# A change to a kernel

A Trainium2 kernel in Tile. Each change is traced through the code before it is run; then its result is given, and at the end why.

## The inputs

The reference program's inputs, by name, type and shape:

~~~text
x: float32 [4, 512, 256]
ctx_2048: float32 [4, 1024, 512]
mask_S_fk1: float32 [512]
mask_S_fk0: float32 [512]
L0_xattn_Wq: float32 [256, 1024]
L0_xattn_Wk: float32 [512, 1024]
L0_xattn_Wv: float32 [512, 1024]
L0_xattn_Wo: float32 [1024, 256]
L0_xattn_bo: float32 [256]
L0_xattn_token_indices_A: int32 [2]
L0_xattn_token_indices_B: int32 [2]
L1_xattn_wq: float32 [256, 256]
L1_xattn_wk: float32 [512, 64]
L1_xattn_wv: float32 [512, 64]
L1_xattn_wo: float32 [256, 256]
L1_xattn_norm_w: float32 [256]
L2_xattn_Wq: float32 [256, 1024]
L2_xattn_Wk: float32 [512, 1024]
L2_xattn_Wv: float32 [512, 1024]
L2_xattn_Wo: float32 [1024, 256]
L2_xattn_bo: float32 [256]
L2_xattn_token_indices_A: int32 [2]
L2_xattn_token_indices_B: int32 [2]
L3_xattn_Wq: float32 [256, 1024]
L3_xattn_Wk: float32 [512, 1024]
L3_xattn_Wv: float32 [512, 1024]
L3_xattn_Wo: float32 [1024, 256]
L3_xattn_bo: float32 [256]
L3_xattn_token_indices_A: int32 [2]
L3_xattn_token_indices_B: int32 [2]
~~~

## The kernel

This version passes the check below. Parts that the changes do not touch are left out, as marked.

~~~python
from contextlib import ExitStack
import concourse.bass as bass
import concourse.tile as tile
from concourse import mybir
from concourse.masks import make_identity
from concourse._compat import with_exitstack
FP = mybir.dt.float32
BF = mybir.dt.bfloat16
I32 = mybir.dt.int32
AF = mybir.ActivationFunctionType
ALU = mybir.AluOpType
AX = mybir.AxisListType
PSUM = bass.MemoryType.PSUM
P = 128
B, S, C = 4, 512, 256
T, CT = 1024, 512
NI = S // P
NT = T // P
KC = C // P
KT = CT // P
EPS = 1e-5
SUPPRESS = 20.0
class Group:
    def __init__(self, **kw):
        self.__dict__.update(kw)
        self.masked = self.l != 1
        self.rows = [slice(64 * j, 64 * (j + 1)) for j in range(2)]
        self.name = f"{self.l}_{self.b}_{self.u}"
def units(b):
    out = []
    for l in range(4):
        for u in range(8):
            out.append(
                Group(l=l, b=b, u=u, p=u, r=u // 2, h=u % 2, first=u == 0, last=u == 7)
            )
    return out
MASKED_TURNS = (
# ... lines 38 to 40 left out
GROUPED_TURNS = (
# ... lines 42 to 44 left out
def order():
    streams = [units(0) + units(2), units(1) + units(3)]
    steps = []
    for turns in zip(MASKED_TURNS, GROUPED_TURNS):
        steps.append([None if s == "." else streams[int(s)].pop(0) for s in turns])
        assert all(g is None or g.masked == (n == 0) for n, g in enumerate(steps[-1]))
    assert not any(streams)
    return steps
@with_exitstack
def kernel_body(ctx: ExitStack, tc: tile.TileContext, a: dict, out: bass.AP):
    nc = tc.nc
    def pool(name, **kw):
        return ctx.enter_context(tc.tile_pool(name=name, bufs=1, **kw))
    sb = pool("sb")
    ps = pool("ps", space=PSUM)
    def t_(shape, tag, name, bufs=1, dtype=FP):
        return sb.tile(shape, dtype, tag=tag, name=name, bufs=bufs)
    ps_all = ps.tile([P, 8, S], FP, tag="ps", name="ps")
    given_back = dict.fromkeys(range(8), 0)
    returns = [0]
    class Place:
        def __init__(self, width=2, beside=None):
            free = given_back
            if width == 2:
                at = min(
                    (n for n in range(0, 8, 2) if n in free and n + 1 in free),
                    key=lambda n: max(free[n], free[n + 1]),
                )
            else:
                at = min(free, key=lambda n: free[n] + (2 if n ^ 1 in free else 0))
                if beside and beside.banks[0] ^ 1 in free:
                    at = beside.banks[0] ^ 1
            self.banks = range(at, at + width)
            for n in self.banks:
                del free[n]
            self.ap = ps_all[:, at : at + width, :].rearrange("p n q -> p (n q)")
        def back(self):
            returns[0] += 1
            for n in self.banks:
                given_back[n] = returns[0]
    st_all = t_([P, 15, 2 * S], "st", "st")
    ACC, TOP = 12, 14
    def st_slot(n):
        return st_all[:, n, :]
    def ring(n):
        return st_slot(n % 12)
    ctx.enter_context(tc.manual_schedule())
    ident = t_([P, P], "ident", "ident")
    make_identity(nc, ident)
# ... lines 94 to 104 left out
    )
    nc.vector.tensor_scalar(row16[:, 1:2], row16[:, 0:1], -1.0, None, ALU.mult)
    def one_row(j):
        t = ident[:, j : j + 1]
        return t
# ... lines 110 to 119 left out
    aug_q = t_([P, S], "aug_q", "aug_q", dtype=BF)
    aug_k = {}
    MASKED = (0, 2, 3)
    NX = 4 * len(MASKED)
    FAR = 4.0 * T
    rank = t_([P, NX], "rank", "rank")
    key_rows = {}
    def order_keys():
# ... lines 128 to 140 left out
        nc.tensor.matmul(tok_all, lhsT=ones, rhs=tok_f, start=True, stop=True)
        def room(n, k=NX):
            return st_slot(ACC)[:, n * 256 : n * 256 + k]
        def square(n):
            return room(n, NX * NX).rearrange("p (j i) -> p j i", i=NX)
        def of_j(t):
            return t.rearrange("p (j o) -> p j o", o=1).to_broadcast([P, NX, NX])
        def of_i(t):
            return t.rearrange("p (o i) -> p o i", o=1).to_broadcast([P, NX, NX])
        tok, valid, first, far = (t_([P, NX], n, n) for n in ("tok", "valid", "first", "far"))
        pos, key = t_([P, NT], "pos", "pos"), t_([P, NT], "key", "key")
        col, some = t_([P, 1], "col", "col"), t_([P, 4], "some", "some")
        before = square(0)
# ... lines 154 to 185 left out
        nc.vector.reduce_sum(key, beyond, axis=AX.X)
# ... lines 187 to 201 left out
        def st_tile(name, shape, _n=[9]):
            _n[0] += 1
            return st_slot(_n[0] // 2)[:, _n[0] % 2 * S :][:, 0 : shape[1]]
# ... lines 205 to 225 left out
    def make_keys():
        key = st_slot(ACC + 1)[:, 0:P]
# ... lines 228 to 230 left out
        for i, l in enumerate(MASKED):
# ... lines 232 to 239 left out
            nc.vector.tensor_scalar(at[0], at[0], part[:, 3:4], None, ALU.mult)
            aug_k[l] = t_([P, P], f"aug_k{l}", f"aug_k{l}", dtype=BF)
            nc.vector.scalar_tensor_tensor(
                aug_k[l], at[1], part[:, 4:5], at[0], ALU.mult, ALU.add
            )
    columns = {}
    def load_column(name):
        t = t_([P, KC], "col" + name, "col" + name)
        nc.sync.dma_start(out=t, in_=a[name].rearrange("(k p) -> p k", p=P))
        columns[name] = t
# ... lines 250 to 252 left out
    def new_state(l, b):
        x_at[l, b] = x_free.pop(0)
        xs[l, b] = x_all[:, x_at[l, b]]
        return xs[l, b]
    def drop_state(l, b):
        x_free.append(x_at[l, b])
    A11, A12, S3, A22, S1, S2, S4 = range(7)
    def of_context(b, i):
        return ctx_t[b][:, 2 * i : 2 * i + 2, :]
    def on_pool(out_, one, other, op):
        nc.gpsimd.tensor_tensor(out_, one, other, op)
    def combine_context(b):
        x = lambda i: of_context(b, i)
        on_pool(x(S1), x(S3), x(A22), ALU.add)
        on_pool(x(S2), x(S1), x(A11), ALU.subtract)
        on_pool(x(S4), x(A12), x(S2), ALU.subtract)
    def combine_context_last(b):
        on_pool(of_context(b, S3), of_context(b, S3), of_context(b, A11), ALU.subtract)
    def load_parts(b, first):
        at_slot = [-1]
        def raw_tile(name, shape):
            if not first:
                return t_(list(shape), "stage", name)
            at_slot[0] += 1
            return st_slot(at_slot[0]).rearrange("p (i c) -> p i c", i=shape[1])
        def part_x():
            raw = raw_tile(f"xraw{b}", (P, NI, C))
            nc.sync.dma_start(out=raw, in_=a["x"][b].rearrange("(i p) c -> p i c", p=P))
            def rest():
                x = new_state(0, b)
                w = Place()
                m = w.ap
                for kc in range(KC):
                    for i in range(NI):
                        nc.tensor.transpose(
                            m[:, kc * S + i * P : kc * S + (i + 1) * P],
                            raw[:, i, kc * P : (kc + 1) * P], ident,
                        )
                return lambda: (nc.scalar.copy(x, m.rearrange("p (k q) -> p k q", q=S)), w.back())
            return rest
        def part_ctx(n):
# ... lines 294 to 296 left out
            for i in range(2):
                nc.gpsimd.indirect_dma_start(
                    out=raw[:, i, :], out_offset=None,
                    in_=a["ctx_2048"].rearrange("b t c -> (b t) c"),
                    in_offset=bass.IndirectOffsetOnAxis(
                        ap=key_rows[b][:, 2 * n + i : 2 * n + i + 1], axis=0
                    ),
                )
            def rest():
                w = Place()
                m = w.ap
                for k in range(KT):
                    for i in range(2):
                        nc.tensor.transpose(
                            m[:, (2 * k + i) * P : (2 * k + i + 1) * P],
                            raw[:, i, k * P : (k + 1) * P], ident,
                        )
                def evacuate():
                    half, at = n // 2, 2 * P * (n % 2)
                    nc.scalar.copy(
                        ctx_t[b][:, 4 * half : 4 * half + 4, at : at + 2 * P],
                        m.rearrange("p (k q) -> p k q", q=2 * P),
                    )
                    w.back()
                    if n == 3:
                        combine_context(b)
                        if not first:
                            combine_context_last(b)
                return evacuate
            return rest
        context = [lambda n=n: part_ctx(n) for n in range(4)]
        return [part_x] + context if first else context + [part_x]
    def w_tile(g, n, kk, bufs):
        return t_([P, kk, P], f"w{n}", f"w{n}_{g.name}", bufs=bufs)
    def load_grouped_kv(g, n):
        w = w_tile(g, "1", KT, 1)
        nc.gpsimd.memset(w, 0.0)
        for k in range(KT):
            nc.sync.dma_start(
                out=w[:, k, :].rearrange("p (g d) -> p g d", d=32)[:, :, 0:16],
                in_=a[f"L1_xattn_w{n}"][k * P : (k + 1) * P, :].rearrange("p (g d) -> p g d", d=16),
            )
        return w
    def load_pair(kind, q, w=None):
        g = masked[2 * q]
        if w is None:
            w = t_([P, KT, 2 * P], "w2", f"w{kind}_{g.name}")
        nc.sync.dma_start(
            out=w,
            in_=a[f"L{g.l}_xattn_W{kind}"][:, g.p * P : (g.p + 2) * P].rearrange("(k p) c -> p k c", p=P),
        )
        weights[kind, q] = w
    weights = {}
    def combine_weights(kind, q):
        w = weights[kind, q]
        t = t_([P, 3, 2, P], "t2", f"t{kind}_{masked[2 * q].name}")
        b11, b12, b21, b22 = (
            w[:, 2 * i : 2 * i + 2, j * P : (j + 1) * P] for i in range(2) for j in range(2)
        )
        t3, t2, t4 = (t[:, i] for i in range(3))
        on_pool(t3, b12, b22, ALU.subtract)
        on_pool(b12, b12, b11, ALU.subtract)
        on_pool(t2, b22, b12, ALU.subtract)
        on_pool(t4, b21, t2, ALU.subtract)
        weights[kind, q] = [b11, b12, b21, b22, t2, t3, t4]
# ... lines 362 to 378 left out
    def load_o(g):
        if g.masked or g.h == 1:
            g.wo = t_([P, C], "wo", f"wo_{g.name}", bufs=3)
        if g.masked:
            nc.sync.dma_start(out=g.wo, in_=a[f"L{g.l}_xattn_Wo"][g.p * P : (g.p + 1) * P, :])
        elif g.h == 1:
            nc.gpsimd.memset(g.wo, 0.0)
            for i in range(4):
                at = 64 * i + 16 * g.r
                nc.sync.dma_start(out=g.wo[32 * i : 32 * i + 16, :], in_=a["L1_xattn_wo"][at : at + 16, :])
    gq = {}
    def k_plain(g, n, w, b, j):
        if n == 0:
            g.kt = t_([P, T], "kt", f"kt_{g.name}", bufs=2)
        place = Place(1)
        m = place.ap
        for k in range(KT):
            nc.tensor.matmul(
                m, lhsT=w[:, k, j * P : (j + 1) * P], rhs=ctx_t[b][:, 4 * n + k, :],
                start=(k == 0), stop=(k == KT - 1),
            )
        return lambda: (nc.scalar.copy(g.kt[:, n * 512 : (n + 1) * 512], m), place.back())
    def pair_products(kind, q):
        pair_of = masked[2 * q : 2 * q + 2]
        b = pair_of[0].b
        b11, t1, b21, b22, t2, t3, t4 = weights[kind, q]
        u2, u3 = (t_([P, S], n, f"{n}_{kind}_{pair_of[0].name}") for n in ("u2", "u3"))
        def to(j, half):
            g = pair_of[j]
            return (g.kt if kind == "k" else g.vt)[:, half * S : (half + 1) * S]
        def product(i, w, out_, then):
            place = Place(1)
            m = place.ap
            x = of_context(b, i)
            if kind == "k":
                for k in range(2):
                    nc.tensor.matmul(m, lhsT=w[:, k, :], rhs=x[:, k, :], start=k == 0, stop=k == 1)
            else:
                for t in range(4):
                    cols = slice(t * P, (t + 1) * P)
                    for k in range(2):
                        nc.tensor.matmul(
                            m[:, cols], lhsT=x[:, k, cols], rhs=w[:, k, :], start=k == 0, stop=k == 1
                        )
            def done():
                nc.scalar.copy(out_, m)
                place.back()
                then()
            return done
        def add(one, other):
            on_pool(one, one, other, ALU.add)
        def p1():
            for j, g in enumerate(pair_of):
                if kind == "k":
                    g.kt = t_([P, T], "kt", f"kt_{g.name}", bufs=2)
                else:
                    g.v = t_([P, NT, P], "v", f"v_{g.name}", bufs=2)
                    g.vt = g.v.rearrange("p t q -> p (t q)")
            return product(A11, b11, u2, lambda: None)
        def p2():
            return product(A12, b21, to(0, 0), lambda: add(to(0, 0), u2))
        def p6():
            return product(S2, t2, to(1, 0), lambda: add(u2, to(1, 0)))
        def p7():
            return product(S3, t3, u3, lambda: add(u3, u2))
        def p4():
            return product(A22, t4, to(0, 1), lambda: add(to(0, 1), u3))
        def p5():
            return product(
                S1, t1, to(1, 1), lambda: (add(u2, to(1, 1)), add(to(1, 1), u3))
            )
        def p3():
            return product(S4, b22, to(1, 0), lambda: add(to(1, 0), u2))
        return [(1.75, p) for p in (p1, p2, p6, p7, p4, p5, p3)]
    def grouped_terms(half, part):
        blocks = ((A11,), (A12,)) if half == 0 else ((A11, S3), (A22,))
        return [(2 * x + k, 2 * part + k) for x in blocks[part] for k in range(2)]
# ... lines 456 to 463 left out
        for half in range(2):
# ... lines 465 to 478 left out
    def v_begin(g, n):
        if n == 0:
            g.v = t_([P, NT, P], "v1", f"v_{g.name}")
        g.v_place = Place(1)
        v_quarter(g, n, 0)
    def v_quarter(g, n, half):
        m = g.v_place.ap
        terms = grouped_terms(n, 0) + grouped_terms(n, 1)
        for t in range(2 * half, 2 * half + 2):
            for i, (x, k) in enumerate(terms):
                nc.tensor.matmul(
                    m[:, t * P : (t + 1) * P],
                    lhsT=ctx_t[g.b][:, x, t * P : (t + 1) * P], rhs=g.wv[:, k, :],
                    start=(i == 0), stop=(i == len(terms) - 1),
                )
# ... lines 494 to 497 left out
        def evacuate():
            nc.scalar.copy(g.v[:, 4 * n : 4 * n + 4, :], m.rearrange("p (t q) -> p t q", q=P))
            w.back()
            if not g.masked:
                v = g.v.rearrange("p t (g d) -> p t g d", d=32)
                nc.scalar.copy(
                    v[:, 4 * n : 4 * n + 4, :, 16:17],
                    ones[:, 0:16].rearrange("p (t g o) -> p t g o", t=4, o=1),
                )
        return evacuate
    def project_q(g):
# ... lines 509 to 516 left out
        for k in range(KC):
            nc.tensor.matmul(m, lhsT=g.wq[:, k, :], rhs=x[:, k, :], start=(k == 0), stop=(k == KC - 1))
        if g.masked and g.last:
            drop_state(g.l, g.b)
        def evacuate():
            if g.masked:
                nc.scalar.mul(g.qt, m, 0.125)
            else:
                for h in range(2):
                    here, there = (slice(64 * i, 64 * (i + 1)) for i in (h, 1 - h))
                    nc.scalar.mul(g.qts[h][here, :], m[here, :], 0.25)
                    nc.scalar.dma_start(out=g.qts[h][there, :], in_=g.qts[h][here, :])
            w.back()
        return evacuate
    def reciprocal_rows(out_, in_, room):
        turned = room[:, 0:S]
        short = t_([P, S // 32, 1], "short", f"short{len(turns)}")
        turns.append(0)
        nc.vector.transpose(turned, in_)
        nc.vector.reciprocal(short, turned.rearrange("p (c r) -> p c r", r=32)[:, :, 0:1])
        nc.vector.transpose(
            out_.rearrange("p (c r) -> p c r", r=32), short.to_broadcast([P, S // 32, 32])
        )
    turns = []
    def norm_square(b):
        gq[b, "xn"] = t_([P, KC, S], "xn", f"xn{b}")
        nc.scalar.activation(gq[b, "xn"], xs[1, b], AF.Square)
    def rms_norm(b, room):
        x, xn, nw = xs[1, b], gq[b, "xn"], columns["L1_xattn_norm_w"]
        w = Place(1)
        m = w.ap
        for k in range(KC):
            nc.tensor.matmul(m, lhsT=ones, rhs=xn[:, k, :], start=(k == 0), stop=(k == KC - 1))
        def evacuate():
            inv = t_([P, S], "stage", f"inv{b}")
            nc.scalar.activation(inv, m, AF.Sqrt, bias=eps, scale=1.0 / C)
            w.back()
            reciprocal_rows(inv, inv, room)
            for k in range(KC):
                nc.vector.scalar_tensor_tensor(
                    xn[:, k, :], x[:, k, :], nw[:, k : k + 1], inv, ALU.mult, ALU.mult
                )
        return evacuate
    def maxima_pair(g, i):
        for odd, w in enumerate(logits_pair(g, i)):
            if i == 0 and odd == 0:
                nc.scalar.copy(g.mx, w.ap)
            else:
                nc.vector.tensor_tensor(g.mx, g.mx, w.ap, ALU.max)
            w.back()
    def logits_pair(g, i):
        ws = [Place(), Place()]
        for odd in range(2):
            for j in range(2):
                rows = slice(64 * odd + 32 * j, 64 * odd + 32 * (j + 1))
                nc.tensor.matmul(
                    ws[odd].ap[:, j * S : (j + 1) * S], lhsT=g.kt[rows, i * P : (i + 1) * P],
                    rhs=g.qt[rows, :], start=True, stop=True,
                )
        return ws
    def lower_queries(g):
        w = Place(1)
        m = w.ap
        for n in range(NI):
            for c in range(4):
                column = NI * (c % 2) + n
                nc.tensor.matmul(
                    m[32 * c : 32 * (c + 1), n * P : (n + 1) * P],
                    lhsT=g.mcol[:, column : column + 1].to_broadcast([P, 32]), rhs=ident,
                    start=True, stop=True,
                )
        nc.vector.scalar_tensor_tensor(g.qt, m, row16[:, 1:2], g.qt, ALU.mult, ALU.add)
        w.back()
    def exponentials_pair(g, i):
        for odd, w in enumerate(logits_pair(g, i)):
            nc.scalar.activation(g.st[2 * i + odd], w.ap, AF.Exp)
            w.back()
    def scores(g, within):
        g.st = [ring(NT * g.n + t) for t in range(NT)]
        g.mx = st_slot(ACC + g.n % 2)
        g.mx_place = Place()
        for t in range(NT):
            w = Place() if t else g.mx_place
            m = w.ap
            keys = slice(t * P, (t + 1) * P)
            for j in range(2):
                nc.tensor.matmul(
                    m[:, j * S : (j + 1) * S], lhsT=g.kt[g.rows[j], keys], rhs=g.qt[g.rows[j], :],
                    start=True, stop=t > 0,
                )
            if t == 0:
                for j in range(2):
                    nc.tensor.matmul(
                        m[:, j * S : (j + 1) * S], lhsT=aug_k[g.l][g.rows[j], keys],
                        rhs=aug_q[g.rows[j], :], start=False, stop=True,
                    )
            nc.scalar.copy(g.st[t], m)
            if t:
                w.back()
                top = g.mx_place.ap
                nc.vector.tensor_tensor(top, top, g.st[t], ALU.max)
            if t == 5:
                within()
    def place_out(g, width=1, beside=None):
        g.place = Place(width, beside)
        g.po, g.psum = g.place.ap[:, 0:S], g.place.ap[:, S:]
    def attend(g, blocks=range(NT)):
        for t in blocks:
            for j in range(2):
                rows = g.rows[j]
                if not g.masked:
                    rows = slice(64 * g.h + 32 * j, 64 * g.h + 32 * (j + 1))
                at, first, last = rows, 0, NT - 1
                if not g.masked:
                    at = slice(64 * (t % 2) + 32 * j, 64 * (t % 2) + 32 * (j + 1))
                    first, last = t % 2, NT - 2 + t % 2
                nc.tensor.matmul(
                    g.po[at, :], lhsT=g.v[:, t, rows], rhs=g.st[t][:, j * S : (j + 1) * S],
                    start=(t == first), stop=(t == last),
                )
    def keep_even(g):
        if g.h == 0:
            gq[g.b, "o"] = t_([P, S], "o1", f"o1_{g.name}")
        nc.scalar.copy(gq[g.b, "o"][64 * g.h : 64 * (g.h + 1), :], g.po[0:64, :])
    def keep_odd(g):
        half = gq[g.b, "o"][64 * g.h : 64 * (g.h + 1), :]
        nc.vector.tensor_tensor(half, half, g.po[64:128, :], ALU.add)
        g.place.back()
    def sums_grouped(g):
        g.place = Place(1)
        g.psum = g.place.ap
        nc.tensor.matmul(
            g.psum, lhsT=sel.rearrange("p g d -> p (g d)"), rhs=gq[g.b, "o"], start=True, stop=True
        )
    def over_quarter(out_, of, op):
        nc.vector.tensor_reduce(
            out_, of.rearrange("p (b x) -> p b x", x=32), AX.X, op, apply_transpose=True
        )
    def over_keys(of, op):
        w = Place(1)
        quarter, half = w.ap[:, 0:32], w.ap[0:64, 32:64]
        other = t_([64, 32], "other", f"other{len(turns)}")
        turns.append(0)
        over_quarter(quarter, of, op)
        nc.vector.tensor_copy(other, quarter[64:128, :])
        nc.vector.tensor_tensor(half, quarter[0:64, :], other, op)
        nc.vector.tensor_copy(other[0:32, :], half[32:64, :])
        return half[0:32, :], other[0:32, :], w
    def max_columns(g):
        one, other, w = over_keys(g.mx, ALU.max)
        g.mcol = t_([P, 2 * NI], "mcol", f"mcol_{g.name}", bufs=3)
        one, other = (t.rearrange("x (c h) -> x h c", h=4) for t in (one, other))
        for h in range(4):
            nc.vector.tensor_tensor(
                g.mcol[32 * h : 32 * (h + 1), :], one[:, h, :], other[:, h, :], ALU.max
            )
        w.back()
    def max_everywhere(g):
        one, other, w = over_keys(g.mx_place.ap, ALU.max)
        every = t_([P, 2 * S // 32, 1], "every", f"every_{g.name}")
        for h in range(4):
            nc.vector.tensor_tensor(every[32 * h : 32 * (h + 1), :, 0], one, other, ALU.max)
        w.back()
        g.mb = g.mx_place.ap
        nc.vector.transpose(
            g.mb.rearrange("p (b r) -> p b r", r=32), every.to_broadcast([P, 2 * S // 32, 32])
        )
    def subtract(g, t):
        nc.vector.tensor_tensor(g.st[t], g.st[t], g.mb, ALU.subtract)
        if t == NT - 1:
            g.mx_place.back()
    def exponentials(g, t):
        st = g.st[t]
        nc.scalar.activation(st, st, AF.Exp)
        if t == 0:
            return
        g.acc = g.mx
        if t < g.now:
            if t < 2:
                running_sum(g, t)
            else:
                summed.append(lambda: running_sum(g, t))
    def attend_last(g):
        place_out(g, 2)
        parts_of = [g.st[t] for t in range(g.now, NT)] + [g.acc]
        def add(n):
            for j in range(2):
                nc.tensor.matmul(
                    g.psum[g.rows[j], :], lhsT=ones[:, 0:64], rhs=parts_of[n][:, j * S : (j + 1) * S],
                    start=(n == 0), stop=(n == NT - g.now),
                )
        for t in range(NT):
            for j in range(2):
                nc.tensor.matmul(
                    g.po[g.rows[j], :], lhsT=g.v[:, t, g.rows[j]], rhs=g.st[t][:, j * S : (j + 1) * S],
                    start=(t == 0), stop=(t == NT - 1),
                )
            if t >= g.now:
                add(t - g.now)
        add(NT - g.now)
        g.ot = t_([P, S], "ot", f"ot_{g.name}", bufs=3)
    def running_sum(g, t):
        nc.gpsimd.tensor_tensor(g.acc, g.st[0] if t == 1 else g.acc, g.st[t], ALU.add)
    def normalise_grouped(g, room):
        g.ot = t_([P, S], "ot", f"ot_{g.name}", bufs=3)
        reciprocal_rows(g.ot, g.psum, room)
        nc.vector.tensor_tensor(g.ot, gq[g.b, "o"], g.ot, ALU.mult)
        g.place.back()
    def reciprocal_sums(g):
        one, other, w = over_keys(g.acc, ALU.add)
        short = t_([P, S // 32, 1], "short", f"short_{g.name}")
        for h in range(4):
            cols = slice(h // 2 * S // 32, (h // 2 + 1) * S // 32)
            nc.vector.tensor_tensor(
                short[32 * h : 32 * (h + 1), :, 0], one[:, cols], other[:, cols], ALU.add
            )
        w.back()
        nc.vector.reciprocal(short, short)
        g.ot = t_([P, S], "ot", f"ot_{g.name}", bufs=3)
        nc.vector.transpose(
            g.ot.rearrange("p (c r) -> p c r", r=32), short.to_broadcast([P, S // 32, 32])
        )
    def normalise(g):
        reciprocal_sums(g)
        scale_out(g)
    def scale_out(g):
        nc.vector.tensor_tensor(g.ot, g.po, g.ot, ALU.mult)
        g.place.back()
    def project_out(g):
        x, acc = xs[g.l, g.b], xs.get((g.l + 1, g.b))
        opens = acc is None
        if opens:
            acc = new_state(g.l + 1, g.b)
        w = Place()
        m = w.ap
        for k in range(KC):
            nc.tensor.matmul(
                m[:, k * S : (k + 1) * S], lhsT=g.wo[:, k * P : (k + 1) * P], rhs=g.ot,
                start=True, stop=True,
            )
        y = m.rearrange("p (k q) -> p k q", q=S)
        def add_last(q):
            nc.vector.tensor_tensor(acc[:, :, q], y[:, :, q], acc[:, :, q], ALU.add)
        def add():
            if g is masked[-1]:
                for i in range(0, NI, 2):
                    add_last(slice(i * P, (i + 2) * P))
                    store(g.b, range(i, i + 2))
                left[g.b] = -1
            elif opens and g.masked:
                bo = columns[f"L{g.l}_xattn_bo"]
                for k in range(KC):
                    nc.vector.scalar_tensor_tensor(
                        acc[:, k, :], y[:, k, :], bo[:, k : k + 1], x[:, k, :], ALU.add, ALU.add
                    )
            else:
                nc.vector.tensor_tensor(acc, y, x if opens else acc, ALU.add)
            if opens and not g.masked:
                drop_state(g.l, g.b)
            w.back()
        left[g.b] -= 1
        return add
    def store(b, blocks=range(NI)):
        x = xs[4, b]
        o = t_([P, NI, C], "stage", f"out{b}_{blocks[0]}")
        w = Place()
        m = w.ap
        for n, i in enumerate(blocks):
            for k in range(KC):
                nc.tensor.transpose(
                    m[:, n * C + k * P : n * C + (k + 1) * P], x[:, k, i * P : (i + 1) * P], ident
                )
        count = len(blocks)
        (nc.vector.tensor_copy if blocks[0] else nc.scalar.copy)(
            o[:, 0:count, :], m[:, 0 : count * C].rearrange("p (i c) -> p i c", c=C)
        )
        if blocks[-1] == NI - 1:
            drop_state(4, b)
        w.back()
        nc.sync.dma_start(
            out=out[b].rearrange("(i p) c -> p i c", p=P)[:, blocks[0] : blocks[-1] + 1, :],
            in_=o[:, 0:count, :],
        )
    steps = order()
    masked = [g for g, _ in steps if g]
    step_of = {(g.l, g.b, g.u): n for n, both in enumerate(steps) for g in both if g}
    for n, g in enumerate(masked):
        g.n = n
    def at(n):
        return steps[n] if 0 <= n < len(steps) else (None, None)
    def masked_at(n):
        return masked[n] if n < len(masked) else None
    def head(g):
        return steps[step_of[1, g.b, 0]][1]
    def share(g):
        g.kt = head(g).kts[g.h]
        if g.h == 1:
            g.qt = steps[step_of[1, g.b, g.u - 1]][1].qts[1]
    parts = {}
    for b in range(B):
        first = next(g for g in masked if (g.b, g.l, g.u) == (b, 0, 0))
        for n, part_of in enumerate(load_parts(b, first.n == 0)):
            at_step = -1
            if first.n:
                before = masked[first.n - 2]
                at_step = step_of[before.l, before.b, before.u] - 5 + n
                if b > 1:
                    at_step = step_of[3, b - 2, 7] + (n if n < 4 else -1)
            parts.setdefault(at_step, []).append(part_of)
    def run(items):
        for _, w in items:
            done = w()
            if callable(done):
                done()
    order_keys()
    rests = [p() for p in parts[-1]]
    g0, g1 = masked[0:2]
    load_pair("k", 0, st_slot(TOP).rearrange("p (k c) -> p k c", c=2 * P))
    load_q(g0)
    load_pair("v", 0)
    load_masks()
    make_keys()
    first_k = weights["k", 0]
    rests[1:1] = [lambda: project_q(g0)]
    rests[4:4] = [lambda j=j: k_plain(masked[j], 0, first_k, g0.b, j) for j in range(2)]
    for w in rests + [lambda: k_plain(g0, 1, first_k, g0.b, 0)]:
        w()()
    load_q(g1)
    for l in (0, 2, 3):
        load_column(f"L{l}_xattn_bo")
    load_column("L1_xattn_norm_w")
    def keys(of):
        return [(1.7, lambda h=h, part=part: k_grouped(of, h, part)) for h in range(2) for part in range(2)]
    def values(of):
        return [(1.8, lambda h=h, part=part: part(of, h)) for h in range(2) for part in (v_begin, v_end)]
    summed = []
    attended = None
    attended_last = None
    count = 0
    ready = []
    left = {b: 32 - 4 for b in range(B)}
    for n in range(len(steps) + 2):
        g, lam = at(n)
        follows, coming = at(n + 1)
        soon = at(n + 2)[1]
        g1, attended = attended, g
        count += 1 if g else 0
        rests = [p() for p in parts.get(n, ())] if n >= 0 else []
        outs, ready = ready, []
        events = []
        late = []
        pairs = []
        def pass_events(us):
            while events and events[0][0] < us:
                events.pop(0)[1]()
        def behind_exponentials():
            pass_events(99.0)
            while late:
                late.pop(0)()
        def pair(i):
            if i == 0:
                behind_exponentials()
            maxima_pair(coming, i)
            if i == NT // 2 - 1:
                max_columns(coming)
        kind, q = None, None
        if g:
            kind, q = ("k", g.n // 2 + 1) if g.n % 2 else ("v", g.n // 2)
            if 2 * q >= len(masked):
                kind = None
            if masked_at(g.n + 2):
                load_q(masked_at(g.n + 2))
            if kind and n > 0:
                load_pair(kind, q)
        if g1:
            load_o(g1)
        for w in summed[:4]:
            w()
        if kind:
            combine_weights(kind, q)
        for w in summed[4:]:
            w()
        summed.clear()
        if attended_last:
            normalise(attended_last)
            outs = [attended_last] + outs
        attended_last = g1
        if coming:
            share(coming)
            coming.mx = st_slot(TOP)
        if lam:
            lam.st = [ring(NT * count + t % 4) for t in range(NT)]
            lam.v = head(lam).v
        queries = []
        for each in (follows, coming if coming and coming.first else None, soon):
            if each and each.masked and not (each.l and each.u == 0):
                queries.append(each)
            elif each and not each.masked and each.h == 0 and (each is coming or not each.first):
                queries.append(each)
        fill = [(1.7, lambda each=each: project_q(each)) for each in queries]
        of_outs = [(1.8, lambda each=each: project_out(each)) for each in outs]
        outs = []
        fill = fill + of_outs if lam else of_outs + fill
        if g1 and (g or lam):
            place_out(g1)
        if g:
            g.now = NT if masked_at(g.n + 1) else 2
            if g1:
                attend(g1, range(0, 4))
            scores(g, lambda: lower_queries(lam) if lam else None)
            max_everywhere(g)
        if lam:
            if g:
                for t in range(4):
                    subtract(g, t)
            for i in range(NT // 2):
                if g1:
                    blocks = range(4, 8) if g else range(NT)
                    attend(g1, blocks[2 * i : 2 * i + 2])
                if coming and not g:
                    pair(i)
                exponentials_pair(lam, i)
                if i:
                    if fill and (i > 1 or g):
                        run([fill.pop(0)])
                    if i == 1:
                        place_out(lam, 1, g1.place if g1 else None)
                    attend(lam, range(2 * i - 2, 2 * i))
            if fill:
                run([fill.pop(0)])
            attend(lam, range(6, 8))
            keep_even(lam)
            late.append(lambda: keep_odd(lam))
        elif g1 and g:
            attend(g1, range(4, 8))
        elif g1:
            attend_last(g1)
            adds = [w() for _, w in fill]
            fill = []
            reciprocal_rows(g1.ot, g1.psum, g1.mx)
            scale_out(g1)
            for add in adds:
                add()
            ready.append(g1)
            attended_last = None
        if n == 0:
            run([(3.4, lambda: k_plain(masked[1], 1, first_k, g.b, 1))])
            combine_context_last(g.b)
        if g:
            for t in range(NT):
                if not lam:
                    events.append((2.0 + 1.2 * t, lambda t=t: subtract(g, t)))
                elif t > 3:
                    events.append((0.0, lambda t=t: subtract(g, t)))
                events.append(
                    ((0.2 + 1.06 * t if lam else 6.3 + 1.22 * t), lambda t=t: exponentials(g, t))
                )
            events.sort(key=lambda e: e[0])
        if coming and (g or not lam):
            pairs += [((6.5 if lam else 13.5 if g else 0.0) + 2.5 * i, i) for i in range(NT // 2)]
        if kind:
            made = pair_products(kind, q)
            if len(fill) > 1 and not lam and not coming:
                made[-1:-1] = [fill.pop()]
            fill += made
        if soon and soon.first:
            fill += keys(soon)
        if follows and follows.l and follows.u == 0:
            fill.append((1.7, lambda: project_q(follows)))
        if soon and soon.first:
            def norm():
                behind_exponentials()
                norm_square(soon.b)
                return rms_norm(soon.b, st_slot(TOP))
            fill.append((1.7, norm))
        fill += [(1.0, rest) for rest in rests]
        if coming and coming.first:
            fill += values(coming)
        now = 0.0
        for us, w in fill:
            while pairs and pairs[0][0] <= now:
                pair(pairs.pop(0)[1])
                now += 1.0
                pairs = [(max(at, now + 1.6), i) for at, i in pairs]
            done = w()
            now += us
            if callable(done):
                pass_events(now)
                done()
        while pairs:
            pair(pairs.pop(0)[1])
        behind_exponentials()
        if coming and not follows:
            lower_queries(coming)
        if lam and lam.h == 1:
            sums_grouped(lam)
            normalise_grouped(lam, st_slot(TOP))
            ready.append(lam)
        third = at(n + 3)[1]
        if third and third.first:
            third.wk = load_grouped_kv(third, "k")
        if third and third.h == 0:
            load_q(third)
        if soon and soon.first:
            soon.wv = load_grouped_kv(soon, "v")
        if coming:
# ... lines 1023 to 1027 left out
def kernel(**inputs):
# ... lines 1029 to 1032 left out
    from concourse.bass_utils import run_bass_kernel_spmd as _run
    nc = _bacc.Bacc("TRN2", target_bir_lowering=False, num_devices=1)
    arrays, args = {}, {}
    for name, value in inputs.items():
        v = _np.ascontiguousarray(value)
        arrays[f"in_{name}_dram"] = v
        args[name] = nc.dram_tensor(
            f"in_{name}_dram", v.shape, _mybir.dt.from_np(v.dtype), kind="ExternalInput"
        ).ap()
    out = nc.dram_tensor("out_0_dram", (B, S, C), _mybir.dt.float32, kind="ExternalOutput").ap()
    with _tile.TileContext(nc) as tc:
# ... lines 1044 to 1047 left out
~~~

## The check

Each version is built for the chip and then run in the instruction-level simulator with its race detector on. The run must end, and the outputs must be finite and agree with the reference within bounds. A version can fail by a data race, a semaphore race, a deadlock, NaN or inf, wrong values, a read of memory that it has not written, or a refusal by the build. The simulator fills memory that was never written with NaN and refuses most reads of bytes that still belong to an earlier tile. Tile gives a tile its slot at its first write; tiles of one tag take their slots in the order in which the code first writes them, while other ready work may be reordered; a deadlock over slots is found when the kernel is built. The race detector takes semaphore waits and drains, with what follows from them, as order. Queue order serves between TensorE's matmuls and transposes, except in the row-tile case below; on another engine it does not order a compute instruction's write after an earlier compute instruction's read, whatever the distance. It also counts as data races, when nothing orders them, two engines on one PSUM bank and 32-partition quadrant, reads included; two matmuls from different row tiles of one tiling mode into one bank and quadrant; and two Pool instructions in which different Q7 cores both read or both write the same 16 partitions, the cores being counted from each operand's start partition. A wait on an engine's compute instruction covers its earlier compute instructions. Most reads of SBUF or PSUM bytes last written under another tensor's name are refused, padding included.

## Change 1, to the kernel above

~~~diff
--- before.py
+++ after.py
@@ -63,25 +63,29 @@
     given_back = dict.fromkeys(range(8), 0)
     returns = [0]
     class Place:
-        def __init__(self, width=2, beside=None):
+        def __init__(self, width=1, near=False):
             free = given_back
-            if width == 2:
-                at = min(
-                    (n for n in range(0, 8, 2) if n in free and n + 1 in free),
+            if near:
+                low = min(
+                    (n for n in free if n % 2 == 0 and n + 1 in free),
                     key=lambda n: max(free[n], free[n + 1]),
                 )
+                self.banks = [low, low + 1]
+                self.flat = ps_all[:, low : low + 2, :].rearrange("p n q -> p (n q)")
             else:
-                at = min(free, key=lambda n: free[n] + (2 if n ^ 1 in free else 0))
-                if beside and beside.banks[0] ^ 1 in free:
-                    at = beside.banks[0] ^ 1
-            self.banks = range(at, at + width)
+                self.banks = sorted(sorted(free, key=lambda n: free[n])[:width])
+            low, high = self.banks[0], self.banks[-1]
+            self.half = [ps_all[:, n, :] for n in self.banks]
+            self.ap = ps_all[:, low : high + 1 : max(high - low, 1), :] if width > 1 else self.half[0]
+            assert len(self.banks) == max(width, 1 + near)
             for n in self.banks:
                 del free[n]
-            self.ap = ps_all[:, at : at + width, :].rearrange("p n q -> p (n q)")
-        def back(self):
+        def back(self, late=0):
             returns[0] += 1
             for n in self.banks:
-                given_back[n] = returns[0]
+                given_back[n] = returns[0] + late
+    def halves(t):
+        return t.rearrange("p (j q) -> p j q", j=2)
     st_all = t_([P, 15, 2 * S], "st", "st")
     ACC, TOP = 12, 14
     def st_slot(n):
@@ -280,8 +284,8 @@
             nc.sync.dma_start(out=raw, in_=a["x"][b].rearrange("(i p) c -> p i c", p=P))
             def rest():
                 x = new_state(0, b)
-                w = Place()
-                m = w.ap
+                w = Place(near=True)
+                m = w.flat
                 for kc in range(KC):
                     for i in range(NI):
                         nc.tensor.transpose(
@@ -303,8 +307,8 @@
                     ),
                 )
             def rest():
-                w = Place()
-                m = w.ap
+                w = Place(near=True)
+                m = w.flat
                 for k in range(KT):
                     for i in range(2):
                         nc.tensor.transpose(
@@ -558,19 +562,20 @@
                 )
         return evacuate
     def maxima_pair(g, i):
+        mx = halves(g.mx)
         for odd, w in enumerate(logits_pair(g, i)):
             if i == 0 and odd == 0:
-                nc.scalar.copy(g.mx, w.ap)
+                nc.scalar.copy(mx, w.ap)
             else:
-                nc.vector.tensor_tensor(g.mx, g.mx, w.ap, ALU.max)
+                nc.vector.tensor_tensor(mx, mx, w.ap, ALU.max)
             w.back()
     def logits_pair(g, i):
-        ws = [Place(), Place()]
+        ws = [Place(2), Place(2)]
         for odd in range(2):
             for j in range(2):
                 rows = slice(64 * odd + 32 * j, 64 * odd + 32 * (j + 1))
                 nc.tensor.matmul(
-                    ws[odd].ap[:, j * S : (j + 1) * S], lhsT=g.kt[rows, i * P : (i + 1) * P],
+                    ws[odd].half[j], lhsT=g.kt[rows, i * P : (i + 1) * P],
                     rhs=g.qt[rows, :], start=True, stop=True,
                 )
         return ws
@@ -589,37 +594,39 @@
         w.back()
     def exponentials_pair(g, i):
         for odd, w in enumerate(logits_pair(g, i)):
-            nc.scalar.activation(g.st[2 * i + odd], w.ap, AF.Exp)
+            nc.scalar.activation(halves(g.st[2 * i + odd]), w.ap, AF.Exp)
             w.back()
-    def scores(g, within):
-        g.st = [ring(NT * g.n + t) for t in range(NT)]
-        g.mx = st_slot(ACC + g.n % 2)
-        g.mx_place = Place()
-        for t in range(NT):
-            w = Place() if t else g.mx_place
-            m = w.ap
+    def scores(g, blocks, within=None):
+        for t in blocks:
+            if t == 0:
+                g.st = [ring(NT * g.n + t) for t in range(NT)]
+                g.mx = st_slot(ACC + g.n % 2)
+                w = g.mx_place = Place(near=True)
+            else:
+                w = Place(2)
             keys = slice(t * P, (t + 1) * P)
             for j in range(2):
                 nc.tensor.matmul(
-                    m[:, j * S : (j + 1) * S], lhsT=g.kt[g.rows[j], keys], rhs=g.qt[g.rows[j], :],
+                    w.half[j], lhsT=g.kt[g.rows[j], keys], rhs=g.qt[g.rows[j], :],
                     start=True, stop=t > 0,
                 )
             if t == 0:
                 for j in range(2):
                     nc.tensor.matmul(
-                        m[:, j * S : (j + 1) * S], lhsT=aug_k[g.l][g.rows[j], keys],
+                        w.half[j], lhsT=aug_k[g.l][g.rows[j], keys],
                         rhs=aug_q[g.rows[j], :], start=False, stop=True,
                     )
-            nc.scalar.copy(g.st[t], m)
-            if t:
+                nc.scalar.copy(g.st[t], w.flat)
+            else:
+                nc.scalar.copy(halves(g.st[t]), w.ap)
                 w.back()
-                top = g.mx_place.ap
+                top = g.mx_place.flat
                 nc.vector.tensor_tensor(top, top, g.st[t], ALU.max)
-            if t == 5:
+            if t == 5 and within:
                 within()
-    def place_out(g, width=1, beside=None):
-        g.place = Place(width, beside)
-        g.po, g.psum = g.place.ap[:, 0:S], g.place.ap[:, S:]
+    def place_out(g, width=1):
+        g.place = Place(width)
+        g.po, g.psum = g.place.half[0], g.place.half[-1]
     def attend(g, blocks=range(NT)):
         for t in blocks:
             for j in range(2):
@@ -661,23 +668,22 @@
         nc.vector.tensor_copy(other, quarter[64:128, :])
         nc.vector.tensor_tensor(half, quarter[0:64, :], other, op)
         nc.vector.tensor_copy(other[0:32, :], half[32:64, :])
-        return half[0:32, :], other[0:32, :], w
+        w.back(late=4)
+        return half[0:32, :], other[0:32, :]
     def max_columns(g):
-        one, other, w = over_keys(g.mx, ALU.max)
+        one, other = over_keys(g.mx, ALU.max)
         g.mcol = t_([P, 2 * NI], "mcol", f"mcol_{g.name}", bufs=3)
         one, other = (t.rearrange("x (c h) -> x h c", h=4) for t in (one, other))
         for h in range(4):
             nc.vector.tensor_tensor(
                 g.mcol[32 * h : 32 * (h + 1), :], one[:, h, :], other[:, h, :], ALU.max
             )
-        w.back()
     def max_everywhere(g):
-        one, other, w = over_keys(g.mx_place.ap, ALU.max)
+        one, other = over_keys(g.mx_place.flat, ALU.max)
         every = t_([P, 2 * S // 32, 1], "every", f"every_{g.name}")
         for h in range(4):
             nc.vector.tensor_tensor(every[32 * h : 32 * (h + 1), :, 0], one, other, ALU.max)
-        w.back()
-        g.mb = g.mx_place.ap
+        g.mb = g.mx_place.flat
         nc.vector.transpose(
             g.mb.rearrange("p (b r) -> p b r", r=32), every.to_broadcast([P, 2 * S // 32, 32])
         )
@@ -723,14 +729,13 @@
         nc.vector.tensor_tensor(g.ot, gq[g.b, "o"], g.ot, ALU.mult)
         g.place.back()
     def reciprocal_sums(g):
-        one, other, w = over_keys(g.acc, ALU.add)
+        one, other = over_keys(g.acc, ALU.add)
         short = t_([P, S // 32, 1], "short", f"short_{g.name}")
         for h in range(4):
             cols = slice(h // 2 * S // 32, (h // 2 + 1) * S // 32)
             nc.vector.tensor_tensor(
                 short[32 * h : 32 * (h + 1), :, 0], one[:, cols], other[:, cols], ALU.add
             )
-        w.back()
         nc.vector.reciprocal(short, short)
         g.ot = t_([P, S], "ot", f"ot_{g.name}", bufs=3)
         nc.vector.transpose(
@@ -741,20 +746,19 @@
         scale_out(g)
     def scale_out(g):
         nc.vector.tensor_tensor(g.ot, g.po, g.ot, ALU.mult)
-        g.place.back()
+        g.place.back(late=6)
     def project_out(g):
         x, acc = xs[g.l, g.b], xs.get((g.l + 1, g.b))
         opens = acc is None
         if opens:
             acc = new_state(g.l + 1, g.b)
-        w = Place()
-        m = w.ap
+        w = Place(2)
         for k in range(KC):
             nc.tensor.matmul(
-                m[:, k * S : (k + 1) * S], lhsT=g.wo[:, k * P : (k + 1) * P], rhs=g.ot,
+                w.half[k], lhsT=g.wo[:, k * P : (k + 1) * P], rhs=g.ot,
                 start=True, stop=True,
             )
-        y = m.rearrange("p (k q) -> p k q", q=S)
+        y = w.ap
         def add_last(q):
             nc.vector.tensor_tensor(acc[:, :, q], y[:, :, q], acc[:, :, q], ALU.add)
         def add():
@@ -779,8 +783,8 @@
     def store(b, blocks=range(NI)):
         x = xs[4, b]
         o = t_([P, NI, C], "stage", f"out{b}_{blocks[0]}")
-        w = Place()
-        m = w.ap
+        w = Place(near=True)
+        m = w.flat
         for n, i in enumerate(blocks):
             for k in range(KC):
                 nc.tensor.transpose(
@@ -853,6 +857,7 @@
     attended = None
     attended_last = None
     count = 0
+    ready_sums = []
     ready = []
     left = {b: 32 - 4 for b in range(B)}
     for n in range(len(steps) + 2):
@@ -897,16 +902,24 @@
         for w in summed[4:]:
             w()
         summed.clear()
-        if attended_last:
-            normalise(attended_last)
-            outs = [attended_last] + outs
-        attended_last = g1
+        before, attended_last = attended_last, g1
+        if before:
+            outs = [before] + outs
+        summed_up, ready_sums = ready_sums, []
+        def normalise_before():
+            for w in summed_up:
+                w()
+            if before:
+                normalise(before)
+        if not g:
+            normalise_before()
         if coming:
             share(coming)
             coming.mx = st_slot(TOP)
         if lam:
             lam.st = [ring(NT * count + t % 4) for t in range(NT)]
             lam.v = head(lam).v
+            lam.room = ring(NT * count)
         queries = []
         for each in (follows, coming if coming and coming.first else None, soon):
             if each and each.masked and not (each.l and each.u == 0):
@@ -917,18 +930,26 @@
         of_outs = [(1.8, lambda each=each: project_out(each)) for each in outs]
         outs = []
         fill = fill + of_outs if lam else of_outs + fill
+        if g:
+            g.now = NT if masked_at(g.n + 1) else 2
+            scores(g, range(0, 4))
+            normalise_before()
         if g1 and (g or lam):
             place_out(g1)
         if g:
-            g.now = NT if masked_at(g.n + 1) else 2
             if g1:
                 attend(g1, range(0, 4))
-            scores(g, lambda: lower_queries(lam) if lam else None)
+            scores(g, range(4, 8), lambda: lower_queries(lam) if lam else None)
             max_everywhere(g)
+        made = pair_products(kind, q) if kind else []
         if lam:
             if g:
                 for t in range(4):
                     subtract(g, t)
+            small = fill[: len(queries)] + made[: 2 - len(queries)]
+            made = made[max(2 - len(queries), 0) :]
+            large = of_outs
+            fill = []
             for i in range(NT // 2):
                 if g1:
                     blocks = range(4, 8) if g else range(NT)
@@ -936,15 +957,16 @@
                 if coming and not g:
                     pair(i)
                 exponentials_pair(lam, i)
+                if i == 1:
+                    place_out(lam)
                 if i:
-                    if fill and (i > 1 or g):
-                        run([fill.pop(0)])
-                    if i == 1:
-                        place_out(lam, 1, g1.place if g1 else None)
                     attend(lam, range(2 * i - 2, 2 * i))
-            if fill:
-                run([fill.pop(0)])
+                    if i < 3 and small:
+                        run([small.pop(0)])
+            for each in large[:1] + small:
+                run([each])
             attend(lam, range(6, 8))
+            fill += large[1:]
             keep_even(lam)
             late.append(lambda: keep_odd(lam))
         elif g1 and g:
@@ -975,7 +997,6 @@
         if coming and (g or not lam):
             pairs += [((6.5 if lam else 13.5 if g else 0.0) + 2.5 * i, i) for i in range(NT // 2)]
         if kind:
-            made = pair_products(kind, q)
             if len(fill) > 1 and not lam and not coming:
                 made[-1:-1] = [fill.pop()]
             fill += made
@@ -1010,7 +1031,7 @@
             lower_queries(coming)
         if lam and lam.h == 1:
             sums_grouped(lam)
-            normalise_grouped(lam, st_slot(TOP))
+            ready_sums.append(lambda lam=lam: normalise_grouped(lam, lam.room))
             ready.append(lam)
         third = at(n + 3)[1]
         if third and third.first:
~~~

### Trace

1. The hunks, in the diff's order.
- `Place`: default width 2 becomes 1. `near` takes an even-aligned free pair and gives `flat`. Otherwise any `width` free banks are taken, with `half` and a strided `ap`. `back(late)` adds to the ordering number. `halves` splits a 2*S row.
- `part_x`, `part_ctx`, `store`: `Place(near=True)` and `w.flat`.
- `maxima_pair`, `logits_pair`, `exponentials_pair`: `Place(2)`, two possibly distant banks, with SBUF operands viewed by `halves`.
- `scores`: takes `blocks`; `mx_place` is a near pair. `place_out` loses `beside`.
- `over_keys`: returns its bank itself, and callers stop calling `w.back()`.
- `scale_out` passes `late=6`; `project_out` uses `Place(2)`.
- Main loop: normalisation of `before` and the grouped sums goes into `normalise_before`. It is called at once without `g`, and after `scores(g, range(0, 4))` with `g`. `lam.room = ring(NT * count)` replaces `st_slot(TOP)` as scratch.
- `fill` and `made` are divided into `small` and `large` in a lam step; `made` is built earlier.
- `normalise_grouped` goes from the end of the step into `ready_sums`, run in the next step.

2. Does `ap` select the right banks? Banks 2 and 5 give `2 : 6 : 3`, so 2 and 5. Banks 2 and 3 give `2 : 4 : 1`. Width 1 gives `half[0]`, [P, S]. With `near`, width stays 1 and `self.banks` has two entries, matching `max(width, 1 + near)`. Each matmul writes one `half` of 512 fp32, exactly one 2 KiB bank. The pattern `[P, 2, 512]` steps banks in the free dimension, partitions stay in dim 0. ScalarE and VectorE may read that form, and the VectorE maximum takes only one input from PSUM. These shapes close.

3. Can eight banks run out? In a step with `g` and `lam`, `mx_place` holds 2, `g1.place` 1 and `lam.place` 1 after i = 1. `logits_pair` at i = 2 takes 4, giving 8. At i = 0 and 1 the total is 7. Small and large items run after both logits places are back, with 4 free, and take 1 or 2. At the new first half of `scores`, the held banks are `before.place` 1, the grouped sum 1, `mx_place` 2 and `w` 2, giving 6. The count holds.

4. Can a near pair be missing although banks are free? At `scores` t = 0 at most two single banks are held, leaving at least two even pairs. At a `rest`, `mx_place` occupies one aligned pair and two singles break at most two more; one pair is left. For `store` inside `add` of `masked[-1]`, `w` breaks at most two pairs of four with no attention place left. The printed uses close. The `Place` calls in `project_q`, `k_grouped` and `order_keys` are left out and stay undecided.

5. `over_keys` calls `w.back(late=4)` before its caller reads `half`. Could another user get that bank in between? `max_columns`, `max_everywhere` and `reciprocal_sums` make no `Place` between the call and their four VectorE reads. A later user's write is traced after those reads, so the tile dependencies order it. `late` only changes the key for choosing a bank.

6. Two row groups write into `half[j]`. In `scores` rows 0:64 go to one bank and 64:128 to the other, as `w.half[0]` and `w.half[1]` differ. In `logits_pair` the four row groups of 32 go to four banks of two live places. No different-row-tile collision is introduced there.

7. Next the deferred grouped normalisation. Who else uses `lam.room` between step n and its use in step n + 1? `count += 1 if g else 0` comes before `lam.room = ring(NT * count)`. Suppose step n has `g.n = 5`: `count` is 6. Then `g.st` is `ring(40..47)`, slots 4..11, and `lam.st` is `ring(48..51)`, slots 0..3. `lam.room` is `ring(48)`, slot 0. If step n has no `g`, `count` already equals the next masked unit's `n`, with the same relation.

8. In step n + 1 the next masked unit has `g.n = 6`. `scores` sets `g.st = [ring(NT * g.n + t) ...]`, so `g.st[0]` is `ring(48)`, slot 0: the same bytes as `lam.room`. For n = 0, 1 and later the identity is the same, since `NT * count` in step n is `NT * g.n` in the next step with `g`.

9. Which comes first there? With `g`, the printed order is `scores(g, range(0, 4))`, then `normalise_before()`. Trip t = 0 copies logits with `nc.scalar.copy(g.st[t], w.flat)` into slot 0. Then the lambda in `summed_up` runs `normalise_grouped(lam, lam.room)`. `reciprocal_rows` does `turned = room[:, 0:S]` and `nc.vector.transpose(turned, in_)`. Columns 0..511 of slot 0, the logits of key block 0 for the first head, become transposed grouped softmax sums.

10. Does anything rewrite `g.st[0]` before its use? The second call is `scores(g, range(4, 8), ...)`; its t = 0 branch is not entered. `subtract(g, 0)` reads and rewrites the slot, then `exponentials(g, 0)` applies Exp. Nothing restores the logits. Tile sees ordered writes to one tensor, so this is not a race: the ScalarE copy, the VectorE transpose and the subtraction follow the traced order.

11. Does such a step exist? The turn strings are left out. There are 96 masked and 32 grouped units, 16 of the latter with `h == 1`. Only a `.` in the masked turns after every one of those 16 would avoid the overwrite. The printed code has a full path for steps with `g` and `lam` together, which points to mostly shared steps.

12. Are the results finite? The sums are of `exp(logit - max)` over 1024 keys, positive and at most 1024. The maximum is the two-head maximum from `maxima_pair`. With logits of spread near 1 a sum is about 40 to 200, with small logits several hundred. `mb` is taken from the true logits (t = 0 stays in PSUM, t >= 1 from uncorrupted slots), so it does not contain these sums. `exp(sum - mb)` passes fp32's range once the difference exceeds about 88. Then inf enters `g.st[0]`, the running sum becomes inf, its reciprocal 0, and `g.po` times 0 gives NaN. With sharply peaked logits every sum would be small and the result only wrong.

13. The remaining places. `gq[b, "o"]` is read by the deferred multiply; the next unit of the same b writes it in `keep_even`, after `normalise_before`. The `ready` order still puts `project_out(lam)` after `normalise_before`, as fill runs later. `coming.mx = st_slot(TOP)` no longer shares scratch with `normalise_grouped`.

14. Forecast: the build should finish and no printed access is unordered. The overwrite of `g.st[0]` by `lam.room` happens on every schedule when a masked unit follows a grouped `h == 1` step. Sums of tens to hundreds fed to Exp most likely overflow first; finite wrong values are the second possibility.

Verdict before the run: it produces NaN or inf (chance of passing: 7 in 100).

### Result

The version produced NaN or inf.

~~~text
NonfiniteError: short_0_1_3_3385 has 32704 nonfinite elements, 49.90234375%
~~~

## Trying a fix

Step 9 found it: scratch `lam.room` overwrites `g.st[0]`. `short_0_1_3` belongs to masked softmax sums; 32704 nonfinite of 65536 broadcast elements means 1022 of 2048 entries, nearly one head. Scratch is needed outside `scores`' slots; `st_slot(TOP)` holds no live maxima until `maxima_pair`, later.

~~~diff
--- before.py
+++ after.py
@@ -920,5 +920,5 @@
             lam.st = [ring(NT * count + t % 4) for t in range(NT)]
             lam.v = head(lam).v
-            lam.room = ring(NT * count)
+            lam.room = st_slot(TOP)
         queries = []
         for each in (follows, coming if coming and coming.first else None, soon):
~~~

The deferred transpose now writes a slot that no `g.st` uses. The preceding step's `max_columns` has already read its maxima there, and the new step's first `maxima_pair` is traced after `normalise_before`. No memory is added and the PSUM places stay as built. The remaining risk is a race or wrong value later in the run, hidden by the early stop, or a left-out use of `TOP`; a pass is the likelier outcome. Chance of passing: 85 in 100.

The patched version passed the check.

The run confirms that the scratch slot was the fault and that the rest of the change passes with it; the patched version was not run on a chip. The patch cures the fault: the deferral and the new places stay. It gives up separate scratch, so the transpose and `maxima_pair` share `TOP` again; step 13's last sentence held for the unpatched version alone. The forecast's possible left-out use of `TOP` did no harm in this run.

## Why change 1 failed

The deciding rule comes from the code: a scratch slot must hold nothing live when the deferred write reaches it, and ordered writes do not protect the value they replace. Before the change, the grouped sums were normalised at the end of the step, in `TOP`, before the next `scores`.

A chip would be harmed too (not run): the code's own order destroys live logits.

The trace in hindsight. Steps 7 to 10 decided it, and their slots recount correctly.

Step 12 is false in "The maximum is the two-head maximum", if that means one maximum for both heads: `NI * (c % 2) + n` selects one per head. Its path "the running sum becomes inf, its reciprocal 0, and `g.po` times 0 gives NaN" is false for this run: the message finds `short` itself nonfinite, in its broadcast form, read before `scale_out`.

Step 11 inferred, with the turn strings left out, that a masked unit follows a grouped `h == 1` step; the failing masked unit 0_1_3 supports that. Step 12's overflow rested on a guess about logit sizes. The result settles nonfinite values against merely finite wrong ones; the message does not itself show an overflow in Exp. It speaks against an infinite sum, whose reciprocal 0 is finite. A sum of zero, with every exponential underflowed, would leave `short` nonfinite. Step 12's last sentence overlooks the zero sum: where the overwritten values lie far below `mb` and the other blocks underflow too, the result is not only wrong but nonfinite. The pass of the patched version clears the `Place` calls that step 4 left undecided.

To carry over. When a computation is deferred into a later step, resolve its scratch slot to a number, and check whether that slot is refilled before the deferred write and read after it.
